# A change to a kernel

A Trainium2 kernel in raw Bass. Each change is traced through the code before it is run; then its result is given, and at the end why.

## The inputs

The reference program's inputs, by name, type and shape:

~~~text
x: float32 [16, 128, 256]
ctx_1024: float32 [16, 128, 256]
L0_xattn_wq: float32 [256, 256]
L0_xattn_wk: float32 [256, 256]
L0_xattn_wv: float32 [256, 256]
L0_xattn_wo: float32 [256, 256]
L0_ffn_w_gate: float32 [768, 256]
L0_ffn_w_up: float32 [768, 256]
L0_ffn_w_down: float32 [256, 768]
L1_xattn_Wq: float32 [256, 256]
L1_xattn_bq: float32 [256]
L1_xattn_Wk: float32 [256, 256]
L1_xattn_bk: float32 [256]
L1_xattn_Wv: float32 [256, 256]
L1_xattn_bv: float32 [256]
L1_xattn_Wo: float32 [256, 256]
L1_xattn_bo: float32 [256]
L1_ffn_norm_gamma: float32 [256]
L1_ffn_slot_norm_gamma: float32 [256]
L1_ffn_slot_embeds: float32 [8, 128, 256]
L1_ffn_w1: float32 [8, 256, 1024]
L1_ffn_b1: float32 [8, 1024]
L1_ffn_w2: float32 [8, 1024, 256]
L1_ffn_b2: float32 [8, 256]
L2_xattn_Wq: float32 [256, 256]
L2_xattn_bq: float32 [256]
L2_xattn_Wk: float32 [256, 256]
L2_xattn_bk: float32 [256]
L2_xattn_Wv: float32 [256, 256]
L2_xattn_bv: float32 [256]
L2_xattn_Wo: float32 [256, 256]
L2_xattn_bo: float32 [256]
L2_ffn_W_r: float32 [256, 256]
L2_ffn_W_k: float32 [256, 256]
L2_ffn_W_v: float32 [256, 256]
L2_ffn_mu_r: float32 [256]
L2_ffn_mu_k: float32 [256]
L3_xattn_Wq: float32 [256, 256]
L3_xattn_bq: float32 [256]
L3_xattn_Wk: float32 [256, 256]
L3_xattn_bk: float32 [256]
L3_xattn_Wv: float32 [256, 256]
L3_xattn_bv: float32 [256]
L3_xattn_Wo: float32 [256, 256]
L3_xattn_bo: float32 [256]
L3_ffn_W1: float32 [8, 256, 1024]
L3_ffn_b1: float32 [8, 1024]
L3_ffn_W2: float32 [8, 1024, 256]
L3_ffn_b2: float32 [8, 256]
L3_ffn_Wr: float32 [256, 8]
L3_ffn_br: float32 [8]
~~~

## The kernel

This version passes the check below. Parts that the changes do not touch are left out, as marked.

~~~python
from contextlib import ExitStack
import numpy as np
import concourse.bass as bass
from concourse import mybir
F32 = mybir.dt.float32
BF16 = mybir.dt.bfloat16
F16 = mybir.dt.float16
U32 = mybir.dt.uint32
I32 = mybir.dt.int32
I16 = mybir.dt.int16
ALU = mybir.AluOpType
ACT = mybir.ActivationFunctionType
AX = mybir.AxisListType
RMAX = bass.bass_isa.ReduceOp.max
B, L, D = 16, 128, 256
P = 128
C = D // P
H, DH = 16, 16
# ... lines 19 to 21 left out
PAIRS = B // 2 - 1
G4 = B // 4
E = 8
HID = 1024
HJ = HID // P
W_SCALE = 2.0 ** 8
SPLIT = ((0, 0), (0, 1), (1, 0))
def enough(eng, sem, value):
    if not isinstance(value, int) or value > 0:
        eng.wait_ge(sem, value)
class Links:
    def __init__(self, eng, sem, per, n):
        self.eng, self.sem, self.per, self.base, self.k = eng, sem, per, n * per, 0
    def __call__(self, ins):
        self.k += 1
        ins.then_inc(self.sem, 1)
        self.eng.wait_ge(self.sem, self.base + self.k)
    def done(self):
        assert self.k == self.per, (self.k, self.per)
class Tiles:
    def __init__(self, nc, ctx, name):
        self.nc, self.ctx, self.name = nc, ctx, name
        self.sems = []
        ctx.callback(self.clear)
    def clear(self):
        self.nc.clear_and_free_semaphores(self.sems)
        self.nc.all_engine_barrier()
    def sb(self, name, shape, dt=F32):
        return self.ctx.enter_context(self.nc.sbuf_tensor(f"{self.name}_{name}", shape, dt))
    def ps(self, name, shape, dt=F32):
        return self.ctx.enter_context(self.nc.psum_tensor(f"{self.name}_{name}", shape, dt))
# ... lines 53 to 66 stand in the diff
NEWTON_STEPS = 3
def layernorm_begin(dve, t):
    link = Links(dve, t.ln_link, 4 + 3 * NEWTON_STEPS, 0)
    for n in range(B):
        last = dve.bn_aggr(t.meanvar[:, n, :], t.stats[:, n, :])
    link(last)
    link(dve.tensor_scalar(t.ln_var[:], t.meanvar[:, :, 1:2], LN_EPS, None, ALU.add))
    link(dve.tensor_scalar(t.ln_half[:], t.ln_var[:].bitcast(I32), 1, None, ALU.logical_shift_right))
    link(dve.tensor_scalar(t.rstd[:].bitcast(I32), t.ln_half[:], -1.0, RSQRT_MAGIC, ALU.mult, ALU.add))
    for _ in range(NEWTON_STEPS):
        link(dve.scalar_tensor_tensor(t.ln_tmp[:], t.rstd[:], -0.5, t.rstd[:], ALU.mult, ALU.mult))
# ... lines 78 to 87 stand in the diff
    t.ln_var = t.sb("ln_var", [P, B, 1])
    t.ln_half = t.sb("ln_half", [P, B, 1], I32)
    t.ln_tmp = t.sb("ln_tmp", [P, B, 1])
    t.rstd = t.sb("rstd", [P, B, 1])
# ... lines 92 to 112 stand in the diff
NQ = NTILES * HALVES
TILE_SHIFT = 8
PART = C * HID
def layernorm_part(dve, t, nth, lo, hi):
    link = Links(dve, t.ln_link, 4 + 3 * NEWTON_STEPS, nth)
    at = slice(lo, hi)
    for n in range(lo, hi):
        last = dve.bn_aggr(t.meanvar[:, n, :], t.stats[:, n, :])
    link(last)
    link(dve.tensor_scalar(t.ln_var[:, at], t.meanvar[:, at, 1:2], LN_EPS, None, ALU.add))
    link(dve.tensor_scalar(t.ln_half[:, at], t.ln_var[:, at].bitcast(I32), 1, None, ALU.logical_shift_right))
    link(dve.tensor_scalar(t.rstd[:, at].bitcast(I32), t.ln_half[:, at], -1.0, RSQRT_MAGIC, ALU.mult, ALU.add))
    for _ in range(NEWTON_STEPS):
        link(dve.scalar_tensor_tensor(t.ln_tmp[:, at], t.rstd[:, at], -0.5, t.rstd[:, at], ALU.mult, ALU.mult))
        link(dve.tensor_tensor(t.ln_tmp[:, at], t.ln_tmp[:, at], t.ln_var[:, at], ALU.mult))
        link(dve.scalar_tensor_tensor(t.rstd[:, at], t.ln_tmp[:, at], 1.5, t.rstd[:, at], ALU.add, ALU.mult))
    link.done()
def autocorrelation(nc, env):
    A, K = env.inputs, env.consts
    NPAIRS = B // 2
    TOPS = 2 * C
    HALF = P // 2
    with ExitStack() as ctx:
        t = Tiles(nc, ctx, "ac")
        layernorm_tiles(t, env)
        X, stats = env.X, env.stats
# ... lines 139 to 144 left out
        early, ident = env.early, env.early.ident
        ctx_all = t.sb("ctx_all", [P, B, D])
        ctxT = t.sb("ctxT", [P, C, B - 4, L])
        xn = t.sb("xn_pair", [P, 2, 2, D])
# ... lines 149 to 165 left out
        mix = t.sb("mix", [P, TOPS, DH])
# ... lines 167 to 172 left out
        ps_k = t.ps("ps_k", [P, 2, D])
        ps_v = t.ps("ps_v", [P, C, 2 * L])
# ... lines 175 to 178 left out
        ctx_in = [t.sem(f"ctx_in{g}") for g in range(G4)]
        ctxT_in = [t.sem(f"ctxT_in{g}") for g in range(1, G4)]
# ... lines 181 to 184 left out
        v_made, v_ready = t.sem("v_made"), t.sem("v_ready")
# ... lines 186 to 195 left out
        def _(sp):
            def load_ctx(g):
                sp.dma_start(ctx_all[:, 4 * g:4 * g + 4], A["ctx_1024"][4 * g:4 * g + 4].rearrange("b l d -> l b d")).then_inc(ctx_in[g], 16)
            def load_ctxT(g):
                sp.dma_start(ctxT[:, :, 4 * g - 4:4 * g], env.ctxT[:, :, 4 * g:4 * g + 4]).then_inc(ctxT_in[g - 1], 16)
            def load_weight(w, name, sem):
                sp.dma_start(w[:], A[f"L0_xattn_{name}"].rearrange("(c p) n -> p c n", p=P)).then_inc(sem, 16)
            rows = A["x"].rearrange("b l d -> l b d")
            sp.dma_start(X[:, 0:4], rows[:, 0:4]).then_inc(x_in[0], 16)
            sp.dma_start(dft[:], K["dft"]).then_inc(dft_in, 16)
# ... lines 206 to 211 left out
            sp.dma_start(idft[:], K["idft"].rearrange("p (a n) -> p a n", a=2)).then_inc(idft_in, 16)
            for tile, name in ((iota, "iota"), (row_mod, "row_mod")):
                sp.dma_start(tile[:], K[name]).then_inc(mix_in, 16)
            sp.dma_start(head_mask[:], K["head_mask"].rearrange("p (a n) -> p a n", a=HC)).then_inc(mix_in, 16)
# ... lines 216 to 220 left out
        def _(pe):
            def spectra(j):
                pe.wait_ge(t.xn_ready, 2 * j + 2)
                pe.wait_ge(ctx_in[j // 2], 16)
# ... lines 225 to 241 left out
            def values(j):
# ... lines 243 to 250 left out
                last.then_inc(v_made, 1)
# ... lines 252 to 288 left out
            pe.wait_ge(early.consts_in, early.CONSTS)
# ... lines 290 to 360 left out
        def _(dve):
# ... lines 362 to 399 left out
            def add_pair(j):
                pair = slice(2 * j, 2 * j + 2)
# ... lines 402 to 437 left out
def attention(nc, env, layer, windowed=False, rotary=False):
    K, W = env.consts, env.attention_inputs[layer]
    SCALE = float(DH) ** -0.5
    with ExitStack() as ctx:
# ... lines 442 to 444 left out
        early = env.early
        ident, slot_of_row, parity_of_row, bias_cols = early.ident, early.slot_of_row, early.parity_of_row, early.bias_cols
        wT = t.sb("wT", [P, 3, C, D])
# ... lines 448 to 452 left out
        xn = t.sb("xn_ring", [P, 4, D])
        xT = t.sb("xT", [P, C, B, L])
        ctxT = t.sb("ctxT", [P, C, B - 4, L])
# ... lines 456 to 465 left out
        ps = t.ps("ps", [P, 8, 512])
# ... lines 467 to 470 left out
        consts_in = t.sem("consts_in")
        w_in = [t.sem(f"w_in{i}") for i in range(3)]
        ctx_in = [t.sem(f"ctx_in{g}") for g in range(1, G4)]
        made_consts, ones_made, bias_made, bo_added = (t.sem(n) for n in ("made_consts", "ones_made", "bias_made", "bo_added"))
# ... lines 475 to 477 left out
        v_made, v_ready = t.sem("v_made"), t.sem("v_ready")
        x_turned, xT_ready = t.sem("x_turned"), t.sem("xT_ready")
# ... lines 480 to 485 left out
        out_made, out_added = t.sem("out_made"), t.sem("out_added")
        consts = []
# ... lines 488 to 508 left out
        def _(sp):
            def load_weight(i):
                sp.dma_start(wT[:, i], W["w"][(0, 2, 3)[i]].rearrange("(c p) n -> p c n", p=P)).then_inc(w_in[i], 16)
            def load_context(g):
                sp.dma_start(ctxT[:, :, 4 * g - 4:4 * g], env.ctxT[:, :, 4 * g:4 * g + 4]).then_inc(ctx_in[g - 1], 16)
# ... lines 514 to 525 left out
        def _(pe):
# ... lines 527 to 561 left out
            def turn_x(n):
                pe.wait_ge(t.xn_ready, n + 1)
                enough(pe, xT_ready, n - 1)
                for c in range(C):
                    last = pe.transpose(ps[:, 6 + n % 2, c * P:(c + 1) * P], xn[:, n % 4, c * P:(c + 1) * P], ident[:])
                last.then_inc(x_turned, 1)
            def add_window(first, banks):
                half = P // 2
# ... lines 570 to 692 left out
        def _(act):
# ... lines 694 to 702 left out
            def queries_out(g, o):
# ... lines 704 to 708 left out
                for a in range(2):
                    to = QT[:, o, 4 * g:4 * g + 4, a]
                    if rotary:
                        last = act.activation(to, q_turned[:, job % 2].rearrange("p (b l) -> p b l", l=L), ACT.Copy,
                                              scale=parity_of_row[:, a:a + 1])
# ... lines 714 to 717 left out
            def x_out(n):
                act.wait_ge(x_turned, n + 1)
                act.activation(xT[:, :, n], ps[:, 6 + n % 2, 0:D].rearrange("p (c l) -> p c l", c=C), ACT.Copy).then_inc(xT_ready, 1)
            def maxima_out(n):
                act.wait_ge(max_turned, n + 1)
                enough(act, shifted, n)
                act.activation(neg_maxT[:], ps_max, ACT.Copy).then_inc(maxT_ready, 1)
            def exponentials(n, pair):
# ... lines 726 to 728 left out
                act.activation(probT[:, n % 2, 2 * pair:2 * pair + 2].rearrange("p r j q -> p r (j q)"), ps[:, at:at + 2], ACT.Exp,
                               scale=SCALE).then_inc(prob_ready, 1)
            def attended_out(n):
                act.wait_ge(att_turned, n + 1)
                enough(act, out_made, n)
                act.activation(attT[:], ps_a[:, 0].rearrange("p (c q) -> p c q", c=C), ACT.Copy).then_inc(attT_ready, 1)
            def sums_out(n):
                act.wait_ge(pv_made, n + 1)
                enough(act, sums_turned, n)
                act.activation(sumsT[:], ps_d, ACT.Copy).then_inc(sumsT_ready, 1)
            act.wait_ge(early.consts_in, early.CONSTS)
            act.wait_ge(early.wk_in, early.key_weights_in(layer))
# ... lines 741 to 775 left out
        def _(dve):
            def prepare():
                dve.memset(neg_max[:], 0.0).then_inc(made_consts, 1)
                dve.wait_ge(early.consts_in, early.CONSTS)
                dve.wait_ge(early.wk_in, early.key_weights_in(layer))
                dve.wait_ge(consts_in, CONSTS)
                dve.tensor_tensor(bq_parity[:], bias_cols[:, BQ].unsqueeze(1).to_broadcast([P, 2, C]),
                                  parity_of_row[:].unsqueeze(2).to_broadcast([P, 2, C]), ALU.mult).then_inc(bias_made, 1)
                if windowed:
                    dve.tensor_copy(window_b[:], window[:]).then_inc(made_consts, 1)
                dve.tensor_copy(ident_b[:], ident[:])
                dve.tensor_copy(slot_sel[:], slot_of_row[:].unsqueeze(2).to_broadcast([P, HR, P])).then_inc(made_consts, 1)
            def normal_x(n):
                enough(dve, x_turned, n - 3)
                dve.tensor_scalar(xn[:, n % 4], t.X[:, n], t.meanvar[:, n, 0:1], t.rstd[:, n],
                                  ALU.subtract, ALU.mult).then_inc(t.xn_ready, 1)
            def add_bias(n):
                dve.tensor_tensor(t.X[:, n], t.X[:, n], bo[:], ALU.add).then_inc(bo_added, 1)
            def rope(job, to, wait_for, ready):
                link = Links(dve, rope_link, 1, job)
                four = [P, 4, L]
                def turn(tile, source, table):
                    return dve.tensor_tensor(tile[:, job % 2].rearrange("p (b l) -> p b l", l=L), source.rearrange("p (b l) -> p b l", l=L),
                                             table[:].unsqueeze(1).to_broadcast(four), ALU.mult)
# ... lines 800 to 811 left out
            def values_out(n):
                dve.wait_ge(v_made, n + 1)
# ... lines 814 to 829 left out
            def add_output(n):
                dve.wait_ge(out_made, n + 1)
                dve.tensor_tensor(t.X[:, n], t.X[:, n], ps_a[:, 1], ALU.add).then_inc(out_added, 1)
            def restate(n):
                dve.wait_ge(out_added, n + 1)
# ... lines 835 to 839 left out
            for g in range(G4):
# ... lines 841 to 845 left out
                for n in range(4 * g, 4 * g + 4):
                    if g + 1 < G4:
                        normal_x(n + 4)
                    add_bias(n)
            if rotary:
                for g in range(G4):
# ... lines 852 to 854 left out
            for pair in range(2):
                maxima(0, pair)
            for n in range(B + 3):
# ... lines 858 to 860 left out
                    normalise(n - 2)
                if n >= 3:
                    add_output(n - 3)
                if n + 1 < B:
                    maxima(n + 1, 1)
                if n >= 3:
                    restate(n - 3)
        @block.gpsimd
        def _(pool):
            for half in range(2):
                pool.memset(v1[:, half * B // 2:(half + 1) * B // 2, :, :, DH:], 1.0).then_inc(ones_made, 1)
def windowed_attention(nc, env):
    attention(nc, env, 1, windowed=True)
def full_attention(nc, env):
# ... lines 875 to 1047 stand in the diff
QBLOCK = 32
NBLOCKS = FF * D // P // QBLOCK
UP, GATE, DOWN = range(3)
TURNED = (GATE, UP, DOWN)
UP_OUT = (((0,), (1,)), ((2,), (3,)), ((4, 5), ()), ((6, 7), ()), ((8, 9), ()), ((10, 11), ()))
UP_MAXIMA = ((2, 3), (4, 5), (6, 7), (8, 9, 10, 11), (), ())
SIG_SLOTS = 4
def low_half(flat):
    return flat.bitcast(I16).rearrange("p (n half) -> p n half", half=2)[:, :, 0]
def quantised_ffn(nc, env):
    A, K = env.inputs, env.consts
    QMAX, WQMAX, SIG_STEPS = 2.0 ** 15 - 1, 7.0, 65536.0
    PAIRS_EACH = 2 * FC
    with ExitStack() as ctx:
        t = Tiles(nc, ctx, "qf")
        layernorm_tiles(t, env)
        X = env.X
        ident = t.sb("ident", [P, P])
        xn = t.sb("xn_ring", [P, 4, D])
        xT = t.sb("xT", [P, C, B * L])
# ... lines 1068 to 1079 left out
        scale = t.sb("scale", [P, 5])
# ... lines 1081 to 1092 left out
        ps = t.ps("ps", [P, 6, 512])
# ... lines 1094 to 1097 left out
        consts_in, made_consts = t.sem("consts_in"), t.sem("made_consts")
        weights_in = [t.sem(f"weights_in{i}") for i in range(3)]
        w_link, w_quantised = t.sem("w_link"), t.sem("w_quantised")
        w_turned, w_high, w_ready = t.sem("w_turned"), t.sem("w_high"), t.sem("w_ready")
        x_max, x_turned, xT_ready = t.sem("x_max"), t.sem("x_turned"), t.sem("xT_ready")
# ... lines 1103 to 1110 left out
        out_made, x_added, out_added = t.sem("out_made"), t.sem("x_added"), t.sem("out_added")
        block = ctx.enter_context(nc.Block())
        def weights_tile(part, at):
            i, m = TURNED[at // 3], at % 3
            flat = (w_outT[:, part].rearrange("p c n -> p (c n)") if i == DOWN else
                    w_inT[:, part, i].rearrange("p k n -> p (k n)"))
            return flat[:, m * 512:(m + 1) * 512]
        def pair(q):
# ... lines 1119 to 1125 left out
        def _(sp):
            sp.dma_start(ident[:], K["ident"]).then_inc(consts_in, 16)
            for i in TURNED:
                w = A[f"L0_ffn_{('w_up', 'w_gate', 'w_down')[i]}"]
                sp.dma_start(raw[i].rearrange("p (c n) -> p c n", n=w.shape[1]),
                             w.rearrange("(c p) n -> p c n", p=P)).then_inc(weights_in[i], 16)
# ... lines 1132 to 1149 left out
        def _(pe):
            def turn_x(n):
                pe.wait_ge(t.xn_ready, n + 1)
                enough(pe, xT_ready, n - 3)
                for c in range(C):
                    last = pe.transpose(ps[:, n % 4, c * P:(c + 1) * P], xn[:, n % 4, c * P:(c + 1) * P], ident[:])
                last.then_inc(x_turned, 1)
            def turn_weights_tile(at):
# ... lines 1158 to 1168 left out
                last.then_inc(w_turned, 1)
# ... lines 1170 to 1172 left out
            def combine_up_maxima():
                pe.wait_ge(max_made, US + 1)
                pe.transpose(ps_out[0:1, 0, 0:P], own_max[:, US:US + 1], ident[:]).then_inc(up_max_turned, 1)
                pe.wait_ge(up_max_made, 1)
                pe.wait_ge(made_consts, 4)
# ... lines 1178 to 1197 left out
            pe.wait_ge(consts_in, 16)
# ... lines 1199 to 1203 left out
            pe.wait_ge(w_ready, 3)
            pe.wait_ge(xT_ready, B)
# ... lines 1206 to 1209 left out
            pe.wait_ge(w_ready, 6)
# ... lines 1211 to 1214 left out
            pe.wait_ge(w_ready, 9)
# ... lines 1216 to 1219 left out
        def _(act):
            def x_out(n):
                act.wait_ge(x_turned, n + 1)
                act.activation(xT[:, :, n * L:(n + 1) * L], ps[:, n % 4, 0:D].rearrange("p (c l) -> p c l", c=C), ACT.Copy).then_inc(xT_ready, 1)
            def x_high_out(g):
                tokens = slice(g * 512, (g + 1) * 512)
                act.wait_ge(x_rounded, g + 1)
                act.activation(xqT[:, 0, :, tokens], x_ints[:, :, tokens], ACT.Copy).then_inc(x_high, 1)
            def weights_high_tile(at):
                act.wait_ge(w_turned, at + 1)
# ... lines 1230 to 1292 left out
        def _(dve):
# ... lines 1294 to 1375 left out
            def add_output(n):
                dve.wait_ge(out_made, n + 1)
                dve.scalar_tensor_tensor(X[:, n], ps_out[:, n % 2, 0:D], unscale[:], X[:, n], ALU.mult, ALU.add).then_inc(x_added, 1)
# ... lines 1379 to 1451 left out
def routed_ffn(nc, env):
    A, K = env.inputs, env.consts
    WB, XB = 3, 3
    HALF = PART // 2
    with ExitStack() as ctx:
        t = Tiles(nc, ctx, "mo")
        layernorm_tiles(t, env)
        xn = t.sb("xn_all", [P, B, D])
        xrow = t.sb("xrow", [P, B, 2, D], F16)
        xT = t.sb("xT", [P, 2, C, P])
        ident = t.sb("ident", [P, P])
# ... lines 1463 to 1495 left out
        pair = t.sb("pair", [P, NQ])
# ... lines 1497 to 1501 left out
        w_raw = t.sb("w_raw", [P, 2, 2, PART])
# ... lines 1503 to 1520 left out
        consts_in, made_consts = t.sem("consts_in"), t.sem("made_consts")
        x_turned, xT_ready = t.sem("x_turned"), t.sem("xT_ready")
# ... lines 1523 to 1531 left out
        turned, xg_ready = t.sem("turned"), t.sem("xg_ready")
# ... lines 1533 to 1581 left out
        def _(pe):
            pe.wait_ge(consts_in, CONSTS)
            def turn_x(n):
                pe.wait_ge(t.xn_ready, n + 1)
                enough(pe, xT_ready, n - 1)
                for c in range(C):
                    last = pe.transpose(ps_t[:, n % 2, c * P:(c + 1) * P], xn[:, n, c * P:(c + 1) * P], ident[:])
                last.then_inc(x_turned, 1)
# ... lines 1590 to 1601 left out
            flat = ps_m[:, 0:(B + 1) * E]
# ... lines 1603 to 1613 left out
            def turn(m):
                pe.wait_ge(gathered[m % XB], 16 * HALVES * (m // XB + 1))
                enough(pe, xg_ready, m - 1)
                for s in range(HALVES):
                    for a in range(2):
                        for c in range(C):
                            last = pe.transpose(ps_t[:, m % 2].bitcast(F16).rearrange("p (a c n) -> p a c n", a=2, c=C)[:, a, c, s * P:(s + 1) * P],
                                                xg[:, m % XB, s, a * D + c * P:a * D + (c + 1) * P], ident_h[:])
                last.then_inc(turned, 1)
# ... lines 1623 to 1654 left out
        def _(act):
# ... lines 1656 to 1679 left out
            for m in range(NTILES):
                act.wait_ge(b_in[m % WB], 32 * (m // WB + 1))
                for j in range(HJ):
# ... lines 1683 to 1686 left out
                    act.activation(h[:, q % 2, j % 2], ps_h[:, q % 3, j % 2], ACT.Relu, bias=b1[:, m % WB, j:j + 1],
                                   scale=1.0 / W_SCALE).then_inc(h_ready, 1)
# ... lines 1689 to 1854 left out
def slot_ffn(nc, env):
    A, K = env.inputs, env.consts
    ES = E * P
    NT = len(ROWS)
    with ExitStack() as ctx:
        t = Tiles(nc, ctx, "sl")
        X, stats = env.X, env.stats
        meanvar = t.sb("meanvar", [P, B, 2])
# ... lines 1863 to 1866 left out
        ident = t.sb("ident", [P, P])
# ... lines 1868 to 1880 left out
        xn = t.sb("xn", [P, B // 2, D])
# ... lines 1882 to 1915 left out
        slots_in, consts_in, b2_in, made_consts, cleared = (t.sem(n) for n in ("slots_in", "consts_in", "b2_in", "made_consts", "cleared"))
# ... lines 1917 to 1930 left out
        eo_made, result_ready, out_made, out_added = (t.sem(n) for n in ("eo_made", "result_ready", "out_made", "out_added"))
# ... lines 1932 to 2184 left out
        def _(dve):
            def row(m):
                kind, i = ROWS[m]
                if kind == "x":
                    if i >= B // 2:
                        dve.wait_ge(row_split, i - B // 2 + 1)
                    dve.tensor_scalar(xn[:, i % (B // 2)], X[:, i], meanvar[:, i, 0:1], x_scale[:, i],
                                      ALU.subtract, ALU.mult).then_inc(row_ready, 1)
# ... lines 2193 to 2197 left out
            def low_part(m):
# ... lines 2199 to 2201 left out
                dve.tensor_tensor(parts[:, 1], whole, parts[:, 0], ALU.subtract).then_inc(row_split, 1)
            def weights_low(e, chunk):
                dve.wait_ge(w_high, CHUNKS * e + chunk + 1)
                dve.scalar_tensor_tensor(weight_chunk((w1[:, e % 2, 1], w2[:, e % 2, 1]), chunk), weight_chunk((w1_in, w2_in), chunk),
                                         w1_scale[:, chunk:chunk + 1] if chunk < C else W_SCALE,
                                         weight_chunk((w1[:, e % 2, 0], w2[:, e % 2, 0]), chunk),
                                         ALU.mult, ALU.subtract).then_inc(w_split, 1)
# ... lines 2209 to 2221 left out
            def dispatch_out(q):
# ... lines 2223 to 2227 left out
                dve.tensor_tensor(disp[:, q % 2, 1], ps_in[:, 0], disp[:, q % 2, 0], ALU.subtract).then_inc(disp_ready, 1)
            def inputs_rest(q):
                for c in range(C):
                    dve.wait_ge(in_ready, C * q + c + 1)
                    dve.tensor_tensor(slot_inT[:, q % 2, 1, c], ps_in[:, c], slot_inT[:, q % 2, 0, c], ALU.subtract).then_inc(in_split, 1)
            def combine_rest(q):
                dve.wait_ge(comb_high, q + 1)
                dve.tensor_tensor(comb_parts[:, q % 2, 1], combT[:], comb_parts[:, q % 2, 0], ALU.subtract).then_inc(comb_split, 1)
            def rest_of_hidden(q, j):
# ... lines 2237 to 2243 left out
                dve.tensor_tensor(hT[:, 1, j], h[:, j % 2], hT[:, 0, j], ALU.subtract).then_inc(h_split, 1)
            def add(q, b):
                at = 4 * (q % G4) + b
                dve.wait_ge(out_made, 4 * q + b + 1)
                dve.tensor_tensor(acc[:, at], acc[:, at], ps_out[:, 0:D + 1], ALU.add).then_inc(out_added, 1)
            def result_of(q, b):
# ... lines 2250 to 2257 left out
                dve.tensor_tensor(result_parts[:, b % 2, 1, 0:D], result[:, b % 2], result_parts[:, b % 2, 0, 0:D],
                                  ALU.subtract).then_inc(result_split, 1)
# ... lines 2260 to 2271 left out
            dve.wait_ge(consts_in, CONSTS)
            dve.tensor_copy(ident_h[:], ident[:]).then_inc(made_consts, 1)
            dve.tensor_copy(ident_b[:], ident[:]).then_inc(made_consts, 1)
            for m in range(4):
                low_part(m)
            dve.tensor_copy(row_sel[:], ident[:, 0:B].unsqueeze(2).to_broadcast([P, B, P])).then_inc(made_consts, 1)
            dve.tensor_scalar(w1_scale[:], gamma_col[:], W_SCALE, None, ALU.mult).then_inc(made_consts, 1)
            dve.tensor_tensor(gamma[:, 0], gamma[:, 0], gamma[:, 1], ALU.mult).then_inc(made_consts, 1)
# ... lines 2280 to 2285 left out
            dve.wait_ge(made_consts, 5)
# ... lines 2287 to 2336 left out
            link = Links(dve, end_link, 10, 0)
            def invert_sums(first, end):
                dve.wait_ge(out_added, B * (E - 1) + end)
                link(dve.reciprocal(acc[:, first:end, D:D + 1], acc[:, first:end, D:D + 1]))
            def finish(first, end):
# ... lines 2342 to 2344 left out
                for n in range(first, end):
                    batch_stats(dve, X, stats, n)
# ... lines 2347 to 2350 left out
                if j % 2 == 1:
                    finish(j - 1, j + 1)
            add(q - 1, 3)
            invert_sums(2 * 4, 3 * 4)
            for b in range(4):
                result_of(q, b)
                if b in (1, 2):
                    finish(2 * 4 + 2 * (b - 1), 2 * 4 + 2 * b)
            add(q, 3)
            invert_sums(3 * 4, B)
            finish(3 * 4, B)
            link.done()
PHASES = [autocorrelation, quantised_ffn, windowed_attention, slot_ffn, full_attention, receptance_ffn, rotary_attention, routed_ffn]
class Env:
# ... lines 2365 to 2371 stand in the diff
    def __init__(self, nc, ctx, env):
        self.env = env
        self.ident = ctx.enter_context(nc.sbuf_tensor("early_ident", [P, P], F32))
        self.slot_of_row = ctx.enter_context(nc.sbuf_tensor("early_slot_of_row", [P, HR], F32))
        self.parity_of_row = ctx.enter_context(nc.sbuf_tensor("early_parity_of_row", [P, 2], F32))
        self.ctxT = ctx.enter_context(nc.sbuf_tensor("early_ctxT", [P, C, 4, L], F32))
        self.wk = ctx.enter_context(nc.sbuf_tensor("early_wk", [P, C, D], F32))
        self.bias_cols = ctx.enter_context(nc.sbuf_tensor("early_bias_cols", [P, 2, C], F32))
        self.consts_in, self.wk_in = (nc.alloc_semaphore(name=f"early_{n}") for n in ("consts_in", "wk_in"))
    CONSTS = 4 * 16
    def load_constants(self, sp):
        for tile, name in ((self.ident, "ident"), (self.slot_of_row, "slot_of_row"), (self.parity_of_row, "parity_of_row")):
            sp.dma_start(tile[:], self.env.consts[name]).then_inc(self.consts_in, 16)
        sp.dma_start(self.ctxT[:], self.env.ctxT[:, :, 0:4]).then_inc(self.consts_in, 16)
    def load_key_weights(self, sp, layer):
        W = self.env.attention_inputs[layer]
# ... lines 2388 to 2391 left out
def build_program(nc, inputs, turned, consts, scratch, out):
    with ExitStack() as ctx:
        X = ctx.enter_context(nc.sbuf_tensor("X", [P, B, D], F32))
        stats = ctx.enter_context(nc.sbuf_tensor("stats", [P, B, 6], F32))
        env = Env(inputs, turned, consts, scratch, out, X, stats)
        env.early = Early(nc, ctx, env)
        for phase in PHASES:
            phase(nc, env)
def constants():
    f8 = np.float64
    tok = np.arange(L, dtype=f8)[:, None]
    freq = np.arange(L // 2, dtype=f8)[None, :]
    angle = 2 * np.pi * tok * freq / L
    cos, sin = np.cos(angle), np.sin(angle)
    sin[:, 0] = np.cos(np.pi * tok[:, 0])
    dft = np.concatenate([cos, sin], axis=1)
    even = 2.0 / L * np.cos(angle).T
# ... lines 2409 to 2417 left out
    tables = {
# ... lines 2419 to 2421 left out
        "cosT": np.cos(position_angle),
        "sinT": np.sin(position_angle) * np.where(row[:, None] % DH < DH // 2, -1, 1),
        "dft": dft,
        "idft": idft,
        "iota": np.broadcast_to(np.arange(DH), (P, DH)),
        "row_mod": (row % DH + P)[:, None],
        "head_mask": np.repeat((row[:, None] // DH == np.arange(HC)[None, :]), DH, axis=1),
        "ident": np.eye(P),
        "half_swap": row[:, None] == (row ^ DH // 2)[None, :],
        "iota_row": np.broadcast_to(np.arange(P), (P, P)),
        "before_row": row[:, None] < row[None, :],
        "place_value": (2 * (np.arange(B)[None, None, :] * L + row[:, None, None]) + np.arange(2)[None, :, None]
                        - B * L).reshape(P, 2 * B),
        "spare_row": 2 * B * L + np.arange(NQ)[None, :] * P + row[:, None],
    }
    return {k: np.ascontiguousarray(v, dtype=np.float32) for k, v in tables.items()}
def kernel(**inputs):
# ... lines 2439 to 2442 left out
    def dram(name, a):
        arrays[name] = np.ascontiguousarray(a)
        return nc.dram_tensor(name, arrays[name].shape, F32, kind="ExternalInput").ap()
    ins = {name: dram(f"in_{name}", a) for name, a in inputs.items()}
    array = {name: np.asarray(a) for name, a in inputs.items()}
    ctxT = dram("ctxT", array["ctx_1024"].reshape(B, L, C, P).transpose(3, 2, 0, 1))
    by_slot = (np.arange(H).reshape(C, R, 2).transpose(0, 2, 1).reshape(H, 1) * DH + np.arange(DH)).reshape(D)
    attention_inputs = {}
    for layer in (1, 2, 3):
        w = {n: array[f"L{layer}_xattn_W{n}"] for n in "qkvo"}
        bias = {n: array[f"L{layer}_xattn_b{n}"] for n in "qkvo"}
        mats = [w["q"].T, w["k"].T, w["v"][by_slot].T, w["o"][:, by_slot].T]
        rows = [bias["q"], bias["k"]]
        attention_inputs[layer] = {
            "w": dram(f"L{layer}_attention_w", np.stack(mats)),
# ... lines 2458 to 2464 stand in the diff
               nc.dram_tensor("pair_rows", [2 * B * L + NQ * P, D], F32, kind="Internal").ap())
    out = nc.dram_tensor("out", [B, L, D], F32, kind="ExternalOutput").ap()
    build_program(nc, ins, turned, consts, scratch, out)
    r = run_bass_kernel_spmd(nc, [arrays], core_ids=[0])
    return r.results[0]["out"]
~~~

## The check

Each version is built for the chip and then run in the instruction-level simulator with its race detector on. The run must end, and the outputs must be finite and agree with the reference within bounds. A version can fail by a data race, a semaphore race, a deadlock, NaN or inf, wrong values, a read of memory that it has not written, or a refusal by the build. The simulator fills memory that was never written with NaN and refuses most reads of bytes that still belong to an earlier tile.

## Change 1, to the kernel above

~~~diff
--- before.py
+++ after.py
@@ -53,14 +53,6 @@
     def sem(self, name):
         self.sems.append(self.nc.alloc_semaphore(name=f"{self.name}_{name}"))
         return self.sems[-1]
-def walk(eng, step):
-    step(0, 0, True, True)
-    step(1, 1, True, True)
-    with eng.Fori(1, PAIRS) as j:
-        step(2 * j, 0, True, True)
-        step(2 * j + 1, 1, True, True)
-    step(B - 2, 0, True, False)
-    step(B - 1, 1, False, False)
 def batch_stats(dve, X, stats, n):
     return dve.bn_stats(stats[:, n, :], X[:, n, :])
 RSQRT_MAGIC = float(0x5F3759DF)
@@ -78,10 +70,6 @@
         link(dve.tensor_tensor(t.ln_tmp[:], t.ln_tmp[:], t.ln_var[:], ALU.mult))
         link(dve.scalar_tensor_tensor(t.rstd[:], t.ln_tmp[:], 1.5, t.rstd[:], ALU.add, ALU.mult))
     link.done()
-def layernorm_apply(dve, t, n, parity):
-    enough(dve, t.xn_used, n - 1)
-    dve.tensor_scalar(t.xn[:, parity, :], t.X[:, n, :], t.meanvar[:, n, 0:1], t.rstd[:, n, :],
-                      ALU.subtract, ALU.mult).then_inc(t.xn_ready, 1)
 def layernorm_tiles(t, env):
     t.X, t.stats = env.X, env.stats
     t.meanvar = t.sb("meanvar", [P, B, 2])
@@ -92,21 +80,6 @@
     t.xn = t.sb("xn", [P, 2, D])
     t.ln_link = t.sem("ln_link")
     t.xn_ready = t.sem("xn_ready")
-def add_to_x(dve, t, n, change, change_made, added):
-    link = Links(dve, t.add_link, 1, n)
-    dve.wait_ge(change_made, n + 1)
-    link(dve.tensor_tensor(t.X[:, n, :], t.X[:, n, :], change, ALU.add))
-    link.done()
-    batch_stats(dve, t.X, t.stats, n).then_inc(added, 1)
-def load_context(sp, t, n, parity):
-    enough(sp, t.ctx_used, n - 1)
-    sp.dma_start(t.ctx_in[:, parity, :], t.ctx_dram[n]).then_inc(t.ctx_ready[parity], 16)
-def context_tiles(t, ctx_dram):
-    t.ctx_dram = ctx_dram
-    t.ctx_in = t.sb("ctx_in", [P, 2, D])
-    t.ctx_ready = [t.sem(f"ctx_ready{i}") for i in range(2)]
-def context_count(n, parity):
-    return 8 * (n - parity) + 16
 TOKENS = 256
 HALVES = TOKENS // P
 NTILES = (2 * B * L + E * (TOKENS - 1)) // TOKENS
@@ -875,173 +848,170 @@
     attention(nc, env, 2)
 def rotary_attention(nc, env):
     attention(nc, env, 3, rotary=True)
-def turned_tiles(t):
-    t.xT = t.sb("xT", [P, C, B, L])
-    t.ps_x = t.ps("ps_x", [P, 2, 512])
-    t.x_turned = t.sem("x_turned")
-    t.xT_ready = t.sem("xT_ready")
-    t.xn_used = t.x_turned
-def turn_x(pe, t, ident):
-    def step(n, parity, one_ahead, two_ahead):
-        pe.wait_ge(t.xn_ready, n + 1)
-        enough(pe, t.xT_ready, n - 1)
-        for c in range(C):
-            last = pe.transpose(t.ps_x[:, parity, c * P:(c + 1) * P], t.xn[:, parity, c * P:(c + 1) * P], ident[:])
-        last.then_inc(t.x_turned, 1)
-    walk(pe, step)
-def turned_x_out(act, t, high=None):
-    def step(n, parity, one_ahead, two_ahead):
-        act.wait_ge(t.x_turned, n + 1)
-        if high is not None:
-            act.activation(high[:, :, n, :], t.ps_x[:, parity, 0:D].rearrange("p (c l) -> p c l", c=C), ACT.Copy)
-        act.activation(t.xT[:, :, n, :], t.ps_x[:, parity, 0:D].rearrange("p (c l) -> p c l", c=C),
-                       ACT.Copy).then_inc(t.xT_ready, 1)
-    walk(act, step)
 def receptance_ffn(nc, env):
-    A, K = env.inputs, env.consts
+    K = env.consts
     with ExitStack() as ctx:
         t = Tiles(nc, ctx, "rf")
         layernorm_tiles(t, env)
-        t.add_link = t.sem("add_link")
-        w_raw = t.sb("w_raw", [P, 3, C, D])
+        X, ident = env.X, env.early.ident
         wT = t.sb("wT", [P, 3, C, D])
-        ident = t.sb("ident", [P, P])
         mu = t.sb("mu", [P, 2, C])
         mu_rest = t.sb("mu_rest", [P, 2, C])
-        xT = t.sb("xT", [P, 2, C, 1 + L])
-        now = t.sb("now", [P, 2, 2, C, L])
-        mixedT = t.sb("mixedT", [P, 2, 2, C, L])
-        keyT = t.sb("keyT", [P, 2, C, L])
-        gate = t.sb("gate", [P, 2, D])
-        change = t.sb("change", [P, D])
-        ps_x = t.ps("ps_x", [P, C, L])
-        ps_w = t.ps("ps_w", [P, 3, 512])
-        ps_r, ps_k, ps_v = (t.ps(f"ps_{n}", [P, D]) for n in "rkv")
-        consts_in, weights_in = t.sem("consts_in"), t.sem("weights_in")
-        w_turned, w_ready, made_consts = t.sem("w_turned"), t.sem("w_ready"), t.sem("made_consts")
-        turned, xT_ready = t.sem("turned"), t.sem("xT_ready")
-        mixed_ready, key_in = t.sem("mixed_ready"), t.sem("key_in")
-        rk_made, key_ready, gate_ready = t.sem("rk_made"), t.sem("key_ready"), t.sem("gate_ready")
+        xn = t.sb("xn_groups", [P, 2, 4, D])
+        xT = t.sb("xT", [P, 2, C, 4, 1 + L])
+        now = t.sb("now", [P, 2, 2, C, 4, L])
+        mixedT = t.sb("mixedT", [P, 2, 2, C, 4, L])
+        keyT = t.sb("keyT", [P, 2, C, 4, L])
+        gate = t.sb("gate", [P, 2, 4, D])
+        change = t.sb("change", [P, 2, 2, D])
+        ps_x = t.ps("ps_x", [P, 4, C, L])
+        ps_r = t.ps("ps_r", [P, 4, D])
+        ps_k = t.ps("ps_k", [P, C, 4, L])
+        ps_v = t.ps("ps_v", [P, 4, D])
+        consts_in, weights_in, zeroed = t.sem("consts_in"), t.sem("weights_in"), t.sem("zeroed")
+        made_consts = t.sem("made_consts")
+        turned, xT_ready, now_ready, mixed_ready = t.sem("turned"), t.sem("xT_ready"), t.sem("now_ready"), t.sem("mixed_ready")
+        r_made, k_made, key_in, key_ready, gate_ready = (t.sem(n) for n in ("r_made", "k_made", "key_in", "key_ready", "gate_ready"))
         v_made, change_made, out_added = t.sem("v_made"), t.sem("change_made"), t.sem("out_added")
-        t.xn_used = turned
         block = ctx.enter_context(nc.Block())
         @block.sync
         def _(sp):
-            for i, name in enumerate(("W_r", "W_k", "W_v")):
-                sp.dma_start(w_raw[:, i], A[f"L2_ffn_{name}"].rearrange("(c p) n -> p c n", p=P)).then_inc(weights_in, 16)
-            sp.dma_start(ident[:], K["ident"]).then_inc(consts_in, 16)
-            for i, name in enumerate(("mu_r", "mu_k")):
-                sp.dma_start(mu[:, i], A[f"L2_ffn_{name}"].rearrange("(c p) -> p c", p=P),
-                             allow_slow_non_contiguous=True).then_inc(consts_in, 16)
+            sp.dma_start(mu[:], env.receptance_mu).then_inc(consts_in, 16)
+            for i in range(3):
+                sp.dma_start(wT[:, i], env.receptance_w[i].rearrange("(c p) n -> p c n", p=P)).then_inc(weights_in, 16)
             env.early.load_key_weights(sp, 3)
         @block.tensor
         def _(pe):
-            def turn(n, parity):
-                pe.wait_ge(t.xn_ready, n + 1)
-                enough(pe, xT_ready, n)
-                for c in range(C):
-                    last = pe.transpose(ps_x[:, c], t.xn[:, parity, c * P:(c + 1) * P], ident[:])
+            def turn(g):
+                pe.wait_ge(t.xn_ready, 4 * g + 4)
+                enough(pe, xT_ready, g)
+                for b in range(4):
+                    for c in range(C):
+                        last = pe.transpose(ps_x[:, b, c], xn[:, g % 2, b, c * P:(c + 1) * P], ident[:])
                 last.then_inc(turned, 1)
-            def receptance_and_key(n, parity):
-                pe.wait_ge(mixed_ready, n + 1)
-                enough(pe, gate_ready, n)
-                enough(pe, key_in, n)
-                for k in range(C):
-                    pe.matmul(ps_r[:], mixedT[:, parity, 0, k], wT[:, 0, k], start=k == 0, stop=k == C - 1)
+            def receptance_and_key(g):
+                pe.wait_ge(mixed_ready, 2 * g + 1)
+                enough(pe, gate_ready, g)
+                for b in range(4):
+                    for k in range(C):
+                        last = pe.matmul(ps_r[:, b], mixedT[:, g % 2, 0, k, b], wT[:, 0, k], start=k == 0, stop=k == C - 1)
+                last.then_inc(r_made, 1)
+                pe.wait_ge(mixed_ready, 2 * g + 2)
+                enough(pe, key_in, C * g)
                 for o in range(C):
                     for k in range(C):
-                        last = pe.matmul(ps_k[:, o * P:(o + 1) * P], wT[:, 1, k, o * P:(o + 1) * P],
-                                         mixedT[:, parity, 1, k], start=k == 0, stop=k == C - 1)
-                last.then_inc(rk_made, 1)
-            def value(n, parity):
-                pe.wait_ge(key_ready, n + 1)
-                enough(pe, out_added, n)
-                for k in range(C):
-                    last = pe.matmul(ps_v[:], keyT[:, parity, k], wT[:, 2, k], start=k == 0, stop=k == C - 1)
-                last.then_inc(v_made, 1)
-            pe.wait_ge(consts_in, 48)
+                        last = pe.matmul(ps_k[:, o].rearrange("p b l -> p (b l)"), wT[:, 1, k, o * P:(o + 1) * P],
+                                         mixedT[:, g % 2, 1, k].rearrange("p b l -> p (b l)"), start=k == 0, stop=k == C - 1)
+                    last.then_inc(k_made, 1)
+            def value(g):
+                pe.wait_ge(key_ready, C * (g + 1))
+                enough(pe, change_made, 2 * g)
+                for b in range(4):
+                    for k in range(C):
+                        last = pe.matmul(ps_v[:, b], keyT[:, g % 2, k, b], wT[:, 2, k], start=k == 0, stop=k == C - 1)
+                    if b % 2:
+                        last.then_inc(v_made, 1)
+            turn(0)
+            turn(1)
             pe.wait_ge(weights_in, 48)
-            for i in range(3):
-                for k in range(C):
-                    for o in range(C):
-                        last = pe.transpose(ps_w[:, i, (k * C + o) * P:(k * C + o + 1) * P],
-                                            w_raw[:, i, o, k * P:(k + 1) * P], ident[:])
-                last.then_inc(w_turned, 1)
-            turn(0, 0)
-            turn(1, 1)
-            pe.wait_ge(w_ready, 3)
-            receptance_and_key(0, 0)
-            def step(n, parity, one_ahead, two_ahead):
-                value(n, parity)
-                if two_ahead:
-                    turn(n + 2, parity)
-                if one_ahead:
-                    receptance_and_key(n + 1, 1 - parity)
-            walk(pe, step)
+            receptance_and_key(0)
+            turn(2)
+            receptance_and_key(1)
+            value(0)
+            turn(3)
+            for g in range(2, G4):
+                receptance_and_key(g)
+                value(g - 1)
+            value(G4 - 1)
         @block.scalar
         def _(act):
-            def x_out(n, parity):
-                act.wait_ge(turned, n + 1)
-                enough(act, mixed_ready, n - 1)
+            def x_out(g):
+                act.wait_ge(turned, g + 1)
+                enough(act, mixed_ready, 2 * (g - 1))
+                act.activation(xT[:, g % 2, :, :, 1:1 + L], ps_x[:].rearrange("p b c l -> p c b l"), ACT.Copy).then_inc(xT_ready, 1)
+                act.wait_ge(xT_ready, g + 1)
                 for i in range(2):
                     for c in range(C):
-                        act.activation(now[:, parity, i, c], ps_x[:, c], ACT.Copy, scale=mu[:, i, c:c + 1])
-                act.activation(xT[:, parity, :, 1:1 + L], ps_x[:], ACT.Copy).then_inc(xT_ready, 1)
-            def key_and_gate_out(n, parity):
-                act.wait_ge(rk_made, n + 1)
-                enough(act, v_made, n - 1)
-                act.activation(keyT[:, parity].rearrange("p c l -> p (c l)"), ps_k[:], ACT.Relu).then_inc(key_in, 1)
-                enough(act, out_added, n - 1)
-                act.activation(gate[:, parity], ps_r[:], ACT.Sigmoid).then_inc(gate_ready, 1)
-            for i in range(3):
-                act.wait_ge(w_turned, i + 1)
-                act.activation(wT[:, i].rearrange("p c n -> p (c n)"), ps_w[:, i], ACT.Copy).then_inc(w_ready, 1)
-            act.wait_ge(consts_in, 48)
-            act.wait_ge(made_consts, 1)
-            x_out(0, 0)
-            x_out(1, 1)
-            key_and_gate_out(0, 0)
-            def step(n, parity, one_ahead, two_ahead):
-                if two_ahead:
-                    x_out(n + 2, parity)
-                if one_ahead:
-                    key_and_gate_out(n + 1, 1 - parity)
-            walk(act, step)
+                        last = act.activation(now[:, g % 2, i, c], xT[:, g % 2, c, :, 1:1 + L], ACT.Copy, scale=mu[:, i, c:c + 1])
+                    last.then_inc(now_ready, 1)
+            def gate_out(g):
+                act.wait_ge(r_made, g + 1)
+                enough(act, change_made, 2 * (g - 1))
+                act.activation(gate[:, g % 2], ps_r[:], ACT.Sigmoid).then_inc(gate_ready, 1)
+            def key_out(g):
+                enough(act, v_made, 2 * (g - 1))
+                for o in range(C):
+                    act.wait_ge(k_made, C * g + o + 1)
+                    act.activation(keyT[:, g % 2, o], ps_k[:, o], ACT.Relu).then_inc(key_in, 1)
+            act.wait_ge(consts_in, 16)
+            act.wait_ge(zeroed, 1)
+            x_out(0)
+            x_out(1)
+            for g in range(G4):
+                gate_out(g)
+                key_out(g)
+                if g + 2 < G4:
+                    x_out(g + 2)
         @block.vector
         def _(dve):
-            def mix(n, parity):
-                dve.wait_ge(xT_ready, n + 1)
-                enough(dve, rk_made, n - 1)
+            def normal_group(g):
+                enough(dve, turned, g - 1)
+                for b in range(4):
+                    n = 4 * g + b
+                    dve.tensor_scalar(xn[:, g % 2, b], X[:, n], t.meanvar[:, n, 0:1], t.rstd[:, n],
+                                      ALU.subtract, ALU.mult).then_inc(t.xn_ready, 1)
+            def mix(g):
+                enough(dve, k_made, C * (g - 1))
                 for i in range(2):
+                    dve.wait_ge(now_ready, 2 * g + i + 1)
                     for c in range(C):
-                        last = dve.scalar_tensor_tensor(mixedT[:, parity, i, c], xT[:, parity, c, 0:L],
-                                                        mu_rest[:, i, c:c + 1], now[:, parity, i, c], ALU.mult, ALU.add)
-                last.then_inc(mixed_ready, 1)
-            def key(n, parity):
-                flat = keyT[:, parity].rearrange("p c l -> p (c l)")
-                dve.wait_ge(key_in, n + 1)
-                dve.tensor_tensor(flat, flat, flat, ALU.mult).then_inc(key_ready, 1)
-            def add_output(n, parity):
-                dve.wait_ge(v_made, n + 1)
-                dve.wait_ge(gate_ready, n + 1)
-                dve.tensor_tensor(change[:], gate[:, parity], ps_v[:], ALU.mult).then_inc(change_made, 1)
-                add_to_x(dve, t, n, change[:], change_made, out_added)
-            dve.memset(xT[:], 0.0).then_inc(made_consts, 1)
+                        last = dve.scalar_tensor_tensor(mixedT[:, g % 2, i, c], xT[:, g % 2, c, :, 0:L], mu_rest[:, i, c:c + 1],
+                                                        now[:, g % 2, i, c], ALU.mult, ALU.add)
+                    last.then_inc(mixed_ready, 1)
+            def key(g):
+                for o in range(C):
+                    dve.wait_ge(key_in, C * g + o + 1)
+                    dve.tensor_tensor(keyT[:, g % 2, o], keyT[:, g % 2, o], keyT[:, g % 2, o], ALU.mult).then_inc(key_ready, 1)
+            def add_output(g):
+                for half in range(2):
+                    k = 2 * g + half
+                    pair = slice(2 * k, 2 * k + 2)
+                    dve.wait_ge(v_made, k + 1)
+                    dve.wait_ge(gate_ready, g + 1)
+                    enough(dve, out_added, k - 1)
+                    dve.tensor_tensor(change[:, k % 2], gate[:, g % 2, 2 * half:2 * half + 2], ps_v[:, 2 * half:2 * half + 2],
+                                      ALU.mult).then_inc(change_made, 1)
+                for half in range(2):
+                    k = 2 * g + half
+                    pair = slice(2 * k, 2 * k + 2)
+                    dve.wait_ge(change_made, k + 1)
+                    dve.tensor_tensor(X[:, pair], X[:, pair], change[:, k % 2], ALU.add).then_inc(out_added, 1)
+                for half in range(2):
+                    k = 2 * g + half
+                    dve.wait_ge(out_added, k + 1)
+                    for n in (2 * k, 2 * k + 1):
+                        batch_stats(dve, X, t.stats, n)
+            dve.memset(xT[:, :, :, :, 0:1], 0.0).then_inc(zeroed, 1)
             layernorm_begin(dve, t)
-            dve.wait_ge(consts_in, 48)
+            normal_group(0)
+            dve.wait_ge(consts_in, 16)
             dve.tensor_scalar(mu_rest[:], mu[:], -1.0, 1.0, ALU.mult, ALU.add).then_inc(made_consts, 1)
-            dve.wait_ge(made_consts, 2)
-            for n in range(2):
-                layernorm_apply(dve, t, n, n)
-            mix(0, 0)
-            def step(n, parity, one_ahead, two_ahead):
-                key(n, parity)
-                if two_ahead:
-                    layernorm_apply(dve, t, n + 2, parity)
-                if one_ahead:
-                    mix(n + 1, 1 - parity)
-                add_output(n, parity)
-            walk(dve, step)
+            normal_group(1)
+            dve.wait_ge(made_consts, 1)
+            mix(0)
+            normal_group(2)
+            mix(1)
+            key(0)
+            normal_group(3)
+            mix(2)
+            add_output(0)
+            key(1)
+            mix(3)
+            add_output(1)
+            key(2)
+            add_output(2)
+            key(3)
+            add_output(3)
 ROUND = 1.5 * 2.0 ** 23
 FF = 768
 FC = FF // P
@@ -2365,7 +2335,7 @@
     def __init__(self, inputs, turned, consts, scratch, out, X, stats):
         self.inputs, self.consts, self.out, self.X, self.stats = inputs, consts, out, X, stats
         self.b1_cols = consts["b1_cols"]
-        self.ctxT, self.attention_inputs = turned
+        self.ctxT, self.attention_inputs, self.receptance_w, self.receptance_mu = turned
         self.x_rows, self.pair_rows = scratch
         self.early = None
 class Early:
@@ -2458,7 +2428,9 @@
             "bias": dram(f"L{layer}_attention_bias", np.stack(rows).reshape(len(rows), C, P).transpose(2, 0, 1)),
             "bv": dram(f"L{layer}_attention_bv", bias["v"][by_slot]),
             "bo": ins[f"L{layer}_xattn_bo"]}
-    turned = (ctxT, attention_inputs)
+    receptance_w = dram("L2_receptance_w", np.stack([array[f"L2_ffn_W_{n}"].T for n in "rkv"]))
+    receptance_mu = dram("L2_receptance_mu", np.stack([array[f"L2_ffn_mu_{n}"] for n in "rk"]).reshape(2, C, P).transpose(2, 0, 1))
+    turned = (ctxT, attention_inputs, receptance_w, receptance_mu)
     consts = {name: dram(f"const_{name}", a) for name, a in constants().items()}
     consts["b1_cols"] = dram("b1_cols", np.asarray(inputs["L3_ffn_b1"]).reshape(E, HJ, P).transpose(0, 2, 1))
     scratch = (nc.dram_tensor("x_rows", [B * L, 2 * D], F16, kind="Internal").ap(),
~~~

### Trace

1. The diff, in its order.
 - Hunks 1 to 3 remove `walk`, `layernorm_apply`, `add_to_x`, `load_context`, `context_tiles` and `context_count`.
 - Hunk 4 removes `turned_tiles`, `turn_x` and `turned_x_out`, and rewrites `receptance_ffn` from 16 rows to 4 groups of 4. It touches SBUF `wT, mu, mu_rest, xn_groups, xT, now, mixedT, keyT, gate, change`; PSUM `ps_x, ps_r, ps_k, ps_v`; and new semaphores `zeroed, now_ready, r_made, k_made`. The local `ident`, the raw weights and the on-chip weight transposes go.
 - Hunk 5 unpacks four items from `turned` in `Env`.
 - Hunk 6 builds `receptance_w` and `receptance_mu` in DRAM.

2. Removed helpers. No remaining printed line calls any of them; the other phases define a local `turn_x` or `load_context`. The rest of their bodies is left out. `t.add_link` and `t.xn_used` served only the removed functions.

3. Do the DRAM operands have the right layout? Before, `ps_w[:, i, (k*C+o)*P...]` held the transpose of `w_raw[:, i, o, k*P...]`, so `wT[p, i, k, n] = W[n, k*P+p]`. Now `W.T` is stacked, and `rearrange("(c p) n -> p c n")` gives `wT[p, i, c, n] = W.T[c*P+p, n]`, the same element. `mu` is `reshape(2, C, P).transpose(2, 0, 1)`, shape [128, 2, 2], equal to `mu[:]`. Order "rkv" and "rk" matches indices 0, 1, 2 and 0, 1. The tuple has four items and four are unpacked.

4. DMA counts. `mu` raises `consts_in` to 16, and both ACT and DVE wait for 16. Three weight DMAs share `weights_in`. PE waits for 48, the full total, so no partial count can satisfy it. The lost `consts_in` wait on PE guarded only the old local `ident`. The new one is `env.early.ident`, for which PE waits in the first phase with `pe.wait_ge(early.consts_in, early.CONSTS)`. `clear` ends each phase with an all-engine barrier, and the tile's context outlives all phases.

5. PSUM. `ps_x` [4,2,128], `ps_r` [4,256], `ps_k` [2,4,128] and `ps_v` [4,256] are 4096 B each, so 2 banks each and 8 banks in all. A `ps_k[:, o]` output is 512 fp32, exactly one bank. Each `ps_r[:, b]` is 1024 B, two groups to a bank. Does `start` of b=1 spoil b=0? Per the Trainium skill's page on PSUM, `first_mm` clears bits and not data; the b=0 group has already had its k=1 matmul, so its sum stays. The same holds for `ps_v`.

6. Bank conflicts. DVE reads `ps_v[:, 0:2]` after `v_made` reaches 2g+1, which is incremented after b=1. PE is then writing b=2 and 3 in the other bank. ACT reads `ps_k[:, 0]` after `k_made` 2g+1 while PE fills `ps_k[:, 1]`, another bank. `ps_r` is read whole after `r_made` g+1 and rewritten after `gate_ready` g. `ps_x` is rewritten after `xT_ready` g; the `now` activations read `xT`, not `ps_x`, so that early release is enough. `ps_v` is rewritten after `change_made` 2g, when both halves of g-1 were read. `ps_k` is rewritten after `key_in` 2g.

7. Column 0 of `xT`. `dve.memset(xT[:, :, :, :, 0:1], 0.0)` writes 16 elements per partition at step 129. `mix` reads `xT[..., 0:L]`, whose first element is that zero. Is DVE's own write ordered with its read? ACT waits `zeroed` 1 before every activation, and `mix` waits `now_ready`, so the memset completed. `x_out` writes only 1:1+L and never touches column 0. The view's fixed dims step evenly, and its last dim has length 1; the encoding carries free dims apart from the channel count, so it fits.

8. `x_out`: input `ps_x` viewed as c, b, l (steps 128, 256, 1), output c, b, l (516, 129, 1); counts 2, 4, 128 agree. ACT then waits `xT_ready` g+1 before reading its own output. `now_ready` is incremented on c=1 only; the same page states that ScalarE's queue is strict FIFO. FIFO alone is issue order, so does c=0 land first? Each of the two activations is a same-engine pipelined op, and the increment fires on completion of the later one. The Trainium skill does not say more; the kernel's `bn_aggr` loop uses the same form on DVE, and both activations have equal size on an engine that streams one element per cycle, so c=0 ends earlier.

9. Slot reuse, with g=2 as a middle trip and 3 as the last. `xn[0]`: `normal_group(2)` waits `turned` 1; g=3 waits 2. `xT[0]` and `now[0]`: `x_out(2)` waits `mixed_ready` 2, both increments of mix(0); g=3 waits 4. ACT's `now` reads of `xT[0]` precede mix(0) through `now_ready`. `mixedT[0]`: `mix(2)` waits `k_made` 2, meaning rk(0) finished, with its `ps_r` matmuls earlier in PE program order; matmuls complete in that order. `keyT[0]`: `key_out(2)` waits `v_made` 2, value(0) complete. `gate[0]`: `gate_out(2)` waits `change_made` 2.

10. `change` slots: k=2g+half, so k%2 = half. Writing k waits `out_added` k-1. For g=1, half 0 waits 1 and half 1 waits 2, both supplied by add_output(0). The X add waits `change_made` k+1, and `bn_stats` waits `out_added` k+1. Rows 2k and 2k+1 match `gate[..., 2*half:...]` since 4g+2half = 2k. All of X is normalised by `normal_group(3)`, before add_output(0).

11. Deadlock walk.
 - PE: turn 0, turn 1, rk 0, turn 2, rk 1, value 0, turn 3, rk 2, value 1, rk 3, value 2, value 3.
 - ACT: x 0, x 1, gate/key 0, x 2, gate/key 1, x 3, gate/key 2, gate/key 3.
 - turn(1) needs `xT_ready` 1 from x 0. rk(0) needs `mixed_ready` 1 from mix(0), which DVE reaches after normal 0 and 1 alone. key_out(0) needs `k_made` 2. turn(2) needs `xn_ready` 12, and normal_group(2) needs only `turned` 1.
 - rk(1) needs `mixed_ready` 4, `gate_ready` 1 and `key_in` 2, all earlier. DVE's mix(2) needs `now_ready` 6 from x 2, which follows turn(2). add_output(0) needs `v_made` 2 from value(0), whose `key_ready` 2 came from key(0).
 - DVE's mix(3) needs x 3, which needs turn(3) after value(0) and `k_made` 4 in key_out(1): both present. rk(2) needs `mixed_ready` 6, given before add_output(0). value(1) needs `key_ready` 4 and `change_made` 2, given.
 - gate_out(2) needs `change_made` 2. key(2) needs `key_in` 6. rk(3) needs `mixed_ready` 8. value(2) needs `key_ready` 6 and `change_made` 4. gate_out(3) needs 4. value(3) needs `key_ready` 8 and `change_made` 6, from add_output(2), before DVE waits for `v_made` 7. No cycle.

12. DVE operands. `scalar_tensor_tensor` takes [128,4,128] inputs, all in SBUF from partition 0. The multiply with `ps_v` has a single PSUM input. `mu_rest` is waited for through `made_consts` 1 before mix(0). `layernorm_begin` closes all its links before `normal_group(0)`. SBUF growth is small: the large new tiles are two of 16 KiB and several of 8 KiB, far from 208 KiB.

13. Arithmetic. now = mu·x, mixed = x_prev·(1-mu) + now, key = relu(·)², change = sigmoid(r)·v: the same as before. `ps_k[:, o]` flattened as (b l) matches `mixedT[:, g%2, 1, k]` flattened as (b l).

14. Weighing. No fault was found. The riskiest new access is `mix` reading the memset column and the ACT-written columns in one operand; `dve.wait_ge(now_ready, 2 * g + i + 1)`, behind ACT's waits on `zeroed` and `xT_ready`, closes it. Left over are unseen callers of the removed helpers and the shared completion of step 8. The forecast is a pass.

Verdict before the run: it passes the check (chance of passing: 90 in 100).

### Result

The version passed the check. It also gave the right result on a Trainium2 chip.

## Why change 1 passed

A near version was refused by the build:

~~~text
AssertionError: scalar_tensor_tensor: in0 and in1 cannot both be in PSUM; an instruction reads at most one non-scalar input from PSUM (copy one to SBUF first)
  line 2415, in build_program: phase(nc, env)
  line 1000, in receptance_ffn: @block.vector
  line 1050, in _: key(0)
  line 1020, in key: dve.scalar_tensor_tensor(keyT[:, g % 2, o], ps_k[:, o], 0.0, ps_k[:, o], ALU.max, ALU.mult).then_inc(key_ready, 1)
~~~

From that version to this one (the hunks that bear on the fault; 4 others are left out):

~~~diff
--- before.py
+++ after.py
@@ -921,5 +872,5 @@
         made_consts = t.sem("made_consts")
         turned, xT_ready, now_ready, mixed_ready = t.sem("turned"), t.sem("xT_ready"), t.sem("now_ready"), t.sem("mixed_ready")
-        r_made, k_made, key_ready, gate_ready = t.sem("r_made"), t.sem("k_made"), t.sem("key_ready"), t.sem("gate_ready")
+        r_made, k_made, key_in, key_ready, gate_ready = (t.sem(n) for n in ("r_made", "k_made", "key_in", "key_ready", "gate_ready"))
         v_made, change_made, out_added = t.sem("v_made"), t.sem("change_made"), t.sem("out_added")
         block = ctx.enter_context(nc.Block())
@@ -947,5 +898,5 @@
                 last.then_inc(r_made, 1)
                 pe.wait_ge(mixed_ready, 2 * g + 2)
-                enough(pe, key_ready, C * g)
+                enough(pe, key_in, C * g)
                 for o in range(C):
                     for k in range(C):
@@ -988,14 +939,18 @@
                 enough(act, change_made, 2 * (g - 1))
                 act.activation(gate[:, g % 2], ps_r[:], ACT.Sigmoid).then_inc(gate_ready, 1)
+            def key_out(g):
+                enough(act, v_made, 2 * (g - 1))
+                for o in range(C):
+                    act.wait_ge(k_made, C * g + o + 1)
+                    act.activation(keyT[:, g % 2, o], ps_k[:, o], ACT.Relu).then_inc(key_in, 1)
             act.wait_ge(consts_in, 16)
             act.wait_ge(zeroed, 1)
             x_out(0)
             x_out(1)
-            gate_out(0)
-            x_out(2)
-            gate_out(1)
-            x_out(3)
-            gate_out(2)
-            gate_out(3)
+            for g in range(G4):
+                gate_out(g)
+                key_out(g)
+                if g + 2 < G4:
+                    x_out(g + 2)
         @block.vector
         def _(dve):
@@ -1015,8 +970,7 @@
                     last.then_inc(mixed_ready, 1)
             def key(g):
-                enough(dve, v_made, 2 * (g - 1))
                 for o in range(C):
-                    dve.wait_ge(k_made, C * g + o + 1)
-                    dve.scalar_tensor_tensor(keyT[:, g % 2, o], ps_k[:, o], 0.0, ps_k[:, o], ALU.max, ALU.mult).then_inc(key_ready, 1)
+                    dve.wait_ge(key_in, C * g + o + 1)
+                    dve.tensor_tensor(keyT[:, g % 2, o], keyT[:, g % 2, o], keyT[:, g % 2, o], ALU.mult).then_inc(key_ready, 1)
             def add_output(g):
                 for half in range(2):
~~~

The easiest place to break was squaring the key. The near version let DVE do it from PSUM: `dve.scalar_tensor_tensor(keyT[:, g % 2, o], ps_k[:, o], 0.0, ps_k[:, o], ALU.max, ALU.mult)`. Its in0 and in1 are both `ps_k[:, o]`, and the build's message names exactly that line, with the rule that an instruction reads at most one non-scalar input from PSUM. The Trainium skill's PSUM page gives the hardware side: VectorE reads a second PSUM tensor input as zeros and reports no error. Without the refusal the key would likely be wrong (not run).

Here ACT evacuates first, `act.activation(keyT[:, g % 2, o], ps_k[:, o], ACT.Relu).then_inc(key_in, 1)`, and DVE squares with three `keyT` operands, all in SBUF. The new semaphore carries both hand-overs: DVE waits `key_in` to `C * g + o + 1`, and PE reuses `ps_k` after `enough(pe, key_in, C * g)`. The wait `enough(act, v_made, 2 * (g - 1))` moves to ACT with the first write of the `keyT` slot. The ACT order `gate_out(g)`, `key_out(g)`, then `x_out(g + 2)` closes no cycle. `add_output` also reads PSUM on DVE, but only once, `ps_v` against `gate` in SBUF.

The trace in hindsight. The forecast was right. Steps 6, 9 and 11 carry it: banks, slots and waits recount as written. Step 12 decided operand legality, but it named only the multiply with `ps_v` and the `mix` inputs. It never set down that `key` reads `keyT` alone, the point where the near version fell; steps 6 and 13 touch it indirectly. Step 14 called the memset column the riskiest access instead. Step 8's order of the two `now` activations rested on an inference from equal sizes; the simulator's race detector accepted it and the chip result was right, though one right run does not prove the order. Step 2 left callers in unprinted lines open; the build and run settle that none broke.

To carry over. When a matmul result's evacuation is fused into a VectorE operation, count its tensor inputs in PSUM: squaring a PSUM tile by naming it as both in0 and in1 is two, and the build refuses it.
